# A change to a kernel

A Trainium2 kernel in raw Bass. Each change is traced through the code before it is run; then its result is given, and at the end why.

## The inputs

From the reference program:

~~~python
kernel_name = 'mk_flamingo_gated_d2_seqx_r8_933bc5'
~~~

The reference program's inputs, by name, type and shape:

~~~text
x: float32 [4, 256, 128]
ctx_2048: float32 [4, 256, 256]
mask_BxS2_fk1: float32 [4, 256]
mask_BxS2_if0: int32 [4, 256]
g_xattn: float32 [2]
g_ffn: float32 [2]
L0_xattn_W_src: float32 [256, 256]
L0_xattn_b_src: float32 [256]
L0_xattn_W_tgt: float32 [128, 128]
L0_xattn_b_tgt: float32 [128]
L0_xattn_W_out: float32 [128, 256]
L0_xattn_b_out: float32 [128]
L0_ffn_Wq: float32 [128, 1024]
L0_ffn_bq: float32 [1024]
L0_ffn_Wk: float32 [128, 1024]
L0_ffn_bk: float32 [1024]
L0_ffn_Wv: float32 [128, 1024]
L0_ffn_bv: float32 [1024]
L0_ffn_Wr: float32 [128, 16]
L0_ffn_br: float32 [16]
L0_ffn_Wo: float32 [256, 128]
L0_ffn_bo: float32 [128]
L1_xattn_W_in: float32 [128, 128]
L1_xattn_b_in: float32 [128]
L1_xattn_g_res: float32 [128]
L1_xattn_g_init: float32 [256]
L1_ffn_gate_w: float32 [8, 128]
L1_ffn_w1: float32 [8, 128, 128]
L1_ffn_b1: float32 [8, 128]
L1_ffn_w2: float32 [8, 128, 128]
L1_ffn_b2: float32 [8, 128]
L1_ffn_w3: float32 [8, 128, 128]
L1_ffn_b3: float32 [8, 128]
L1_ffn_sw1: float32 [256, 128]
L1_ffn_sw2: float32 [256, 128]
L1_ffn_sw3: float32 [128, 256]
~~~

## The kernel

This version passes the check below. Parts that the changes do not touch are left out, as marked.

~~~python
from contextlib import ExitStack
import concourse.bass as bass
from concourse import mybir
F32 = mybir.dt.float32
BF16 = mybir.dt.bfloat16
I32 = mybir.dt.int32
U32 = mybir.dt.uint32
ALU = mybir.AluOpType
ACT = mybir.ActivationFunctionType
AX = mybir.AxisListType
P = 128
B = 4
T = 256
TT = T // P
D = 128
DC = 256
CC = DC // P
H1, HD1 = 8, 16
QUADS, SETS = 4, 2
NH, NA, HD2 = 16, 4, 64
E = 8
HALVES = 2
EPS = 1e-5
MASKED = -1e30
ACT_RING, DVE_RING = 4, 4
ROW_BIAS = HD1
ROW_MAX = HD1 + 1
def uses(step):
    what, b, i = step
    if what == "pt2":
        return (1, 0) if i % 2 else (0, 1)
    return {
        "plan_a": (0, 1), "plan_b": (0, 1), "plan_c": (0, 1), "ktab": (0, 2), "depool": (0, 1),
        "masks": (1, 0), "kv": (0, 2), "q": (0, 1), "norm": (1, 0),
        "s1": (0, 4), "max1": (0, 1), "st1": (4, 0), "pv1": (1, 0), "heads1": (0, 1), "o1": (1, 0), "y1": (0, 1),
        "route": (0, 1), "qkv2": (3, 0), "s2": (2, 0), "pv2": (1, 0), "y2": (0, 1),
        "y3": (0, 1),
        "gate": (0, 1), "gate_t": (1, 0), "wide": (0, 4), "up": (1, 0), "down": (0, 1),
        "shared": (1, 1), "y4": (0, 1),
    }.get(what, (0, 0))
ORDER = """
stat:0.0 masks:0.0 stat:1.0 norm:1.0 norm:0.0 plan_a:0.0 masks:1.0 consts:0.0 q:0.0 kv:0.0 stat:2.0 s1:0.0
stat:3.0 s1:0.1 max1:0.0 q:1.0 plan_b:0.0 gates:0.0 u:0.0 st1:0.0 max1:0.1 kv:1.0 st1:0.1 s1:1.0 pv1:0.0
depool:0.0 pv1:0.1 masks:2.0 max1:1.0 heads1:0.0 base:0.0 s1:1.1 o1:0.0 y1:0.0 masks:3.0 st1:1.0 stat:0.1
norm:2.0 norm:0.1 depool:1.0 max1:1.1 plan_c:0.0 route:0.0 pv1:1.0 q:2.0 st1:1.1 kv:2.0 base:0.1 pv1:1.1
qkv2:0.0 heads1:1.0 s2:0.0 s2:0.1 s1:2.0 scale2:0.0 scale2:0.1 kv:3.0 pt2:0.0 o1:1.0 pt2:0.1 gather:0.0
pt2:0.2 depool:2.0 pt2:0.3 pv2:0.0 s1:2.1 pv2:0.1 max1:2.0 gather:1.0 y2:0.0 ktab:0.0 base:0.2 base:1.0 y1:1.0
stat:1.1 stat:0.2 gather:2.0 st1:2.0 norm:1.1 norm:3.0 norm:0.2 route:1.0 max1:2.1 q:3.0 y3:0.0 stat:0.3
st1:2.1 s1:3.0 pv1:2.0 qkv2:1.0 norm:0.3 s2:1.0 max1:3.0 s2:1.1 scale2:1.0 s1:3.1 pt2:1.0 scale2:1.1 gate:0.0
pv1:2.1 pt2:1.1 pt2:1.2 base:1.1 pt2:1.3 pv2:1.0 pv2:1.1 max1:3.1 heads1:2.0 y2:1.0 base:1.2 o1:2.0 depool:3.0
base:2.0 y1:2.0 stat:2.1 gate_t:0.0 stat:1.2 st1:3.0 norm:2.1 norm:1.2 route:2.0 st1:3.1 gather:3.0 y3:1.0
pv1:3.0 pv1:3.1 stat:1.3 wide:0.0 qkv2:2.0 s2:2.0 s2:2.1 norm:1.3 up:0.0 scale2:2.0 scale2:2.1 heads1:3.0
up:0.1 base:2.1 pt2:2.0 pt2:2.1 pt2:2.2 pt2:2.3 gate:1.0 pv2:2.0 down:0.0 down:0.1 pv2:2.1 o1:3.0 up:0.2
y2:2.0 base:2.2 up:0.3 base:3.0 stat:2.2 y1:3.0 up:0.4 stat:3.1 down:0.2 down:0.3 up:0.5 down:0.4 up:0.6
norm:3.1 gate_t:1.0 norm:2.2 down:0.5 route:3.0 up:0.7 wide:1.0 shared:0.0 down:0.6 up:1.0 up:1.1 y3:2.0
stat:2.3 down:0.7 qkv2:3.0 up:1.2 norm:2.3 s2:3.0 s2:3.1 down:1.0 down:1.1 base:3.1 scale2:3.0 gate:2.0 up:1.3
scale2:3.1 y4:0.0 pt2:3.0 up:1.4 down:1.2 shared:1.0 up:1.5 down:1.3 pt2:3.1 pt2:3.2 gate_t:2.0 down:1.4
up:1.6 pt2:3.3 up:1.7 wide:2.0 pv2:3.0 pv2:3.1 down:1.5 up:2.0 y2:3.0 stat:3.2 down:1.6 down:1.7 up:2.1
down:2.0 up:2.2 base:3.2 up:2.3 norm:3.2 down:2.1 down:2.2 down:2.3 y3:3.0 stat:3.3 shared:2.0 up:2.4 up:2.5
norm:3.3 down:2.4 up:2.6 gate:3.0 y4:1.0 down:2.5 shared:3.0 gate_t:3.0 down:2.6 up:2.7 wide:3.0 up:3.0
down:2.7 up:3.1 up:3.2 down:3.0 up:3.3 down:3.1 up:3.4 down:3.2 down:3.3 up:3.5 down:3.4 up:3.6 up:3.7
down:3.5 down:3.6 down:3.7 y4:2.0 y4:3.0
"""
def make_schedule():
    steps = []
    for word in ORDER.split():
        what, numbers = word.split(":")
        b, i = numbers.split(".")
        steps.append((what, int(b), int(i)))
    return steps
SCHEDULE = make_schedule()
ACT_AT, DVE_AT = {}, {}
# ... lines 73 to 75 left out
    ACT_AT[_step], DVE_AT[_step] = _act, _dve
    _act += uses(_step)[0]
    _dve += uses(_step)[1]
def order_of(name):
    return {step: n for n, step in enumerate(s for s in SCHEDULE if s[0] == name)}
STAT_AT, NORM_AT = order_of("stat"), order_of("norm")
NORMS = list(NORM_AT)
XN_BUFS = 4
EXPERT_BUFS = 3
XW_BUFS = 4
WARM_UP = 24
def expert(k):
    return ("down", k // E, k % E)
def columns(*fields):
    at, out = 0, {}
    for name, width in fields:
        out[name] = (at, at + width)
        at += width
    return out, at
PACK_A, PACK_A_W = columns(("wk", SETS * CC * P), ("bk", SETS), ("wq", SETS * P), ("bq", SETS),
                           ("wv", CC * D), ("bv", D), ("mask_col", B * TT))
MASK_ROWS = 65
PACK_C, PACK_C_W = columns(("ident", P), ("tri", P), ("ones", P), ("decay", 2 * P), ("position", T), ("row", 1))
PACK_B, PACK_B_W = columns(("wo_x", D), ("wo_u", D), ("b_out", D), ("wr", NH), ("br", NH),
                           ("wo2", 2 * D), ("bo", D), ("w_in", D), ("b_in", D), ("g_res", 1), ("g_init", D),
                           ("gates", 4))
PACK_E, PACK_E_W = columns(("gate", E), ("b1", E), ("b2", E), ("b3", E), ("sw1", HALVES * P), ("sw2", HALVES * P),
                           ("sw3", HALVES * D), ("w1", E * D), ("w3", E * D), ("w2", E * D))
GATE_ROWS = 3 * 32 + 2 * E
HEAD_W = 3 * (HD2 + 1)
def flamingo(nc, x, ctx_tok, ctx_feat, pack_a, pack_b, pack_c, pack_e, mask_sel, mask, lens,
             head_w, dp_rows, out):
    with ExitStack() as stack:
        def sb(name, shape, dt=F32):
            return stack.enter_context(nc.sbuf_tensor(name, shape, dt))
        def sem(name):
            return stack.enter_context(nc.semaphore(name))
# ... lines 113 to 125 left out
        def A(name):
            return wa[:, PACK_A[name][0]:PACK_A[name][1]]
        def W(name):
            return wb[:, PACK_B[name][0]:PACK_B[name][1]]
        def C(name):
            return wc[:, PACK_C[name][0]:PACK_C[name][1]]
        def X(name):
            return we[:, PACK_E[name][0]:PACK_E[name][1]]
        ident = C("ident")
# ... lines 135 to 139 left out
        masks = sb("masks", [P, B, 2, T])
        base = [sb(f"base{k}", [P, 2, TT, D]) for k in range(3)]
        silu_b1 = sb("silu_b1", [P, E])
        kd = sb("kd", [P, E])
        ktab = sb("ktab", [E, D])
        p2 = sb("p2", [P, 2, NA, TT, T])
# ... lines 146 to 170 left out
        mx = sb("mx", [P, 2, SETS, TT, P])
# ... lines 172 to 174 left out
        o1 = sb("o1", [P, TT, D])
# ... lines 176 to 190 left out
        sum2 = sb("sum2", [P, B, NA, TT])
        rec2 = sb("rec2", [P, B, NA, TT])
# ... lines 193 to 204 left out
        gpack = sb("gpack", [P, B, TT, P])
# ... lines 206 to 214 left out
        act_banks = [stack.enter_context(nc.psum_tensor(f"act_bank{i}", [P, 512], F32)) for i in range(ACT_RING)]
        dve_banks = [stack.enter_context(nc.psum_tensor(f"dve_bank{i}", [P, 512], F32)) for i in range(DVE_RING)]
        def abank(n):
            return act_banks[n % ACT_RING]
        def dbank(n):
            return dve_banks[n % DVE_RING]
        act_full, act_done = sem("act_full"), sem("act_done")
        dve_full, dve_done = sem("dve_full"), sem("dve_done")
        x_in = [sem(f"x_in{b}") for b in range(B)]
        cT_in = [sem(f"cT_in{b}") for b in range(B)]
        ctok_in = sem("ctok_in")
        mask_in, mask_sel_in, mask_rows_done = sem("mask_in"), sem("mask_sel_in"), sem("mask_rows_done")
        wa_in, ident_in, wc_in, wb_in, we_in = (sem("wa_in"), sem("ident_in"), sem("wc_in"), sem("wb_in"),
                                                sem("we_in"))
        lens_in, lens_cast = sem("lens_in"), sem("lens_cast")
        tanh_done = sem("tanh_done")
        gated_done = sem("gated_done")
        base_done = [sem(f"base_done{k}") for k in range(3)]
        rows_set, tables_set = sem("rows_set"), sem("tables_set")
        w_in_made = sem("w_in_made")
        stats_done = sem("stats_done")
        rstd_done = sem("rstd_done")
        xn_done = sem("xn_done")
        v1_done = sem("v1_done")
        v_ones = sem("v_ones")
        heads_done, head_rows_done = sem("heads_done"), sem("head_rows_done")
        head_in = [sem(f"head_in{b}") for b in range(B)]
        late_head_in = [sem(f"late_head_in{b}") for b in range(B)]
        bq8_done, b2h_done = sem("bq8_done"), sem("b2h_done")
        nm2_done = sem("nm2_done")
        rec2_done = sem("rec2_done")
        p2_scaled = sem("p2_scaled")
# ... lines 247 to 257 left out
        def tiles(t, b):
            return t[:, b * TT:(b + 1) * TT, :]
        def x_of(k, b):
            return tiles(resid[k], b)
        def load_x(queue, b):
            queue.dma_start(tiles(xs, b), x.rearrange("b (t p) d -> p (b t) d", p=P)[:, b * TT:(b + 1) * TT, :]
                            ).then_inc(x_in[b], 16)
        def load_ctx(queue, b):
            queue.dma_start(cT[:, b], ctx_feat.rearrange("(c p) (b t) -> p b c t", p=P, b=B)[:, b]
                            ).then_inc(cT_in[b], 16)
        def load_batch(queue, b):
            load_x(queue, b)
            load_ctx(queue, b)
        @block.sync
        def _(sp):
            sp.dma_start(wc[:, 0:P], pack_c[:, 0:P]).then_inc(ident_in, 16)
            load_x(sp, 0)
            sp.wait_ge(rows_set, 1)
            for r in (0, 32):
                sp.dma_start(mrow[r:r + 1, :], mask).then_inc(mask_in, 16)
            load_ctx(sp, 0)
            for step in SCHEDULE:
                what, b, i = step
                if what == "route":
                    if b >= 2:
                        sp.wait_ge(act_full, ACT_AT[("qkv2", b - 2, 0)] + 3)
                        sp.wait_ge(b2h_done, b - 1)
                        sp.wait_ge(bq8_done, b - 1)
                    sp.wait_ge(heads_done, b + 1)
                    for a in range(NA // 2):
                        h = sp.value_load(heads[0:1, b, a:a + 1], min_val=0, max_val=NH - 1)
                        sp.dma_start(w2h[:, b % 2, a].rearrange("p m d -> p (m d)"),
                                     head_w[bass.ds(h, 1)].rearrange("h p w -> (h p) w")).then_inc(head_in[b], 16)
                elif what == "depool":
                    sp.wait_ge(dve_done, DVE_AT[step] + 1)
                    sp.dma_start(dp_rows[b].rearrange("(n p) d -> p n d", p=P), tiles(dp, b)
                                 ).then_inc(dp_out[b], 16)
                elif what == "y4":
                    sp.wait_ge(dve_done, DVE_AT[step] + 1)
                    sp.dma_start(out.rearrange("b (t p) d -> p (b t) d", p=P)[:, b * TT:(b + 1) * TT, :],
                                 tiles(outs, b)).then_inc(out_done[b], 16)
            for b in range(B):
                sp.wait_ge(out_done[b], 16)
        @block.tensor
        def _(pe):
            def take_act(n):
                if n >= ACT_RING:
                    pe.wait_ge(act_done, n - ACT_RING + 1)
                return abank(n)
            def take_dve(n):
                if n >= DVE_RING:
                    pe.wait_ge(dve_done, n - DVE_RING + 1)
                return dbank(n)
            for step in SCHEDULE:
                what, b, i = step
                na, nd = ACT_AT[step], DVE_AT[step]
                if what == "masks":
                    bank = take_act(na)
                    if b == 0:
                        pe.wait_ge(ident_in, 16)
                        for k in range(WARM_UP):
                            pe.transpose(bank[:, 0:P], ident, ident)
                        pe.wait_ge(mask_sel_in, 16)
                        pe.wait_ge(mask_rows_done, 1)
                    for m in range(2):
                        mm = pe.matmul(bank[:, m * T:(m + 1) * T], msel[:, m * P:(m + 1) * P],
                                       mrow[:, b * T:(b + 1) * T], start=True, stop=True)
                    mm.then_inc(act_full, 1)
                elif what == "kv":
                    if b == 0:
                        pe.wait_ge(wa_in, 16)
# ... lines 329 to 334 left out
                                           start=(c == 0), stop=(c == CC - 1))
                    mm.then_inc(dve_full, 1)
                    bank = take_dve(nd + 1)
                    for t in range(TT):
                        for c in range(CC):
                            mm = pe.matmul(bank[:, t * D:(t + 1) * D], cT[:, b, c, t * P:(t + 1) * P],
                                           A("wv")[:, c * D:(c + 1) * D], start=(c == 0), stop=(c == CC - 1))
                    mm.then_inc(dve_full, 1)
                elif what == "norm":
                    if b == 0 and i == 0:
                        pe.wait_ge(ident_in, 16)
                    pe.wait_ge(xn_done, NORM_AT[step] + 1)
                    bank = take_act(na)
                    for t in range(TT):
                        mm = pe.transpose(bank[:, t * P:(t + 1) * P], xn[:, NORM_AT[step] % XN_BUFS, t, :], ident)
                    mm.then_inc(act_full, 1)
                elif what == "q":
                    if b == 0:
                        pe.wait_ge(wa_in, 16)
                    pe.wait_ge(act_done, ACT_AT[("norm", b, 0)] + 1)
                    bank = take_dve(nd)
                    for s in range(SETS):
# ... lines 357 to 376 left out
                elif what == "plan_c":
                    pe.wait_ge(dve_done, DVE_AT[("plan_b", 0, 0)] + 1)
                    bank = take_dve(nd)
                    pe.matmul(bank[:, 0:B], counts_w[:, 0, :], bound[:, 0, :], start=True, stop=True)
# ... lines 381 to 383 left out
                elif what == "ktab":
# ... lines 385 to 392 left out
                    bank = take_dve(nd + 1)
                    pe.transpose(bank[0:E, 0:D], kd[:], ident).then_inc(dve_full, 1)
                elif what == "depool":
                    pe.wait_ge(wc_in, 16)
# ... lines 397 to 402 left out
                elif what == "s1":
                    pe.wait_ge(dve_done, DVE_AT[("q", b, 0)] + 1)
                    pe.wait_ge(dve_done, DVE_AT[("kv", b, 0)] + 1)
                    banks = [take_dve(nd + j) for j in range(QUADS)]
                    for t in range(TT):
# ... lines 408 to 413 left out
                elif what == "max1":
                    pe.wait_ge(dve_done, DVE_AT[("s1", b, i)] + QUADS)
                    bank = take_dve(nd)
                    for t in range(TT):
                        mm = pe.transpose(bank[:, t * P:(t + 1) * P], mx[:, b % 2, i, t, :], ident)
                    mm.then_inc(dve_full, 1)
                elif what == "st1":
                    pe.wait_ge(dve_done, DVE_AT[("max1", b, i)] + 1)
                    banks = [take_act(na + j) for j in range(QUADS)]
                    for c in range(TT):
# ... lines 424 to 429 left out
                elif what == "pv1":
                    pe.wait_ge(v1_done, b + 1)
                    bank = take_act(na)
                    pe.wait_ge(act_done, ACT_AT[("st1", b, i)] + QUADS)
                    for c in range(TT):
                        for j in range(QUADS):
# ... lines 436 to 440 left out
                elif what == "heads1":
                    pe.wait_ge(act_done, ACT_AT[("pv1", b, 0)] + 1)
                    pe.wait_ge(act_done, ACT_AT[("pv1", b, 1)] + 1)
                    bank = take_dve(nd)
                    for t in range(TT):
# ... lines 446 to 449 left out
                elif what == "o1":
                    pe.wait_ge(dve_done, DVE_AT[("heads1", b, 0)] + 1)
                    bank = take_act(na)
                    for t in range(TT):
                        mm = pe.transpose(bank[:, t * P:(t + 1) * P], o1[:, t, :], ident)
                    mm.then_inc(act_full, 1)
                elif what == "y1":
                    if b == 0:
                        pe.wait_ge(wb_in, 16)
                    bank = take_dve(nd)
                    pe.wait_ge(act_done, ACT_AT[("o1", b, 0)] + 1)
                    for t in range(TT):
                        pe.matmul(bank[:, t * D:(t + 1) * D], xnT[0][:, b % 2, t * P:(t + 1) * P], W("wo_x"),
# ... lines 463 to 466 left out
                elif what == "route":
                    pe.wait_ge(act_done, ACT_AT[("norm", b, 1)] + 1)
                    bank = take_dve(nd)
                    pe.matmul(bank[:, 0:NH], xsum[:, b:b + 1].to_broadcast([P, P]), W("wr"), start=True, stop=True
                              ).then_inc(dve_full, 1)
                elif what == "qkv2":
                    pe.wait_ge(head_in[b], NA // 2 * 16)
                    pe.wait_ge(late_head_in[b], NA // 2 * 16)
                    for m in range(2):
                        bank = take_act(na + m)
# ... lines 477 to 486 left out
                elif what == "s2":
                    pe.wait_ge(act_done, ACT_AT[("qkv2", b, 0)] + 2)
                    banks = [take_act(na + j) for j in range(2)]
                    for t in range(TT):
# ... lines 491 to 496 left out
                elif what == "pt2":
                    pe.wait_ge(p2_scaled, NA * b + i + 1)
                    bank = take_act(na) if i % 2 else take_dve(nd)
                    for c in range(TT):
# ... lines 501 to 599 left out
        def _(act):
# ... lines 601 to 610 left out
            for step in SCHEDULE:
# ... lines 612 to 616 left out
                if what == "gates":
                    act.wait_ge(wb_in, 16)
                    act.activation(tg[:], W("gates"), ACT.Tanh).then_inc(tanh_done, 1)
                elif what == "ktab":
                    act.wait_ge(we_in, 16)
# ... lines 622 to 629 left out
                elif what == "norm":
                    if b >= 2:
                        if i == 0:
                            act.wait_ge(dve_full, DVE_AT[("y1", b - 2, 0)] + 1)
                        elif i == 1:
                            act.wait_ge(act_full, ACT_AT[("qkv2", b - 2, 0)] + 3)
                        elif i == 2:
                            act.wait_ge(dve_full, DVE_AT[("y3", b - 2, 0)] + 1)
                        else:
                            act.wait_ge(dve_full, DVE_AT[("shared", b - 2, 0)] + 1)
                            act.wait_ge(dve_done, DVE_AT[("wide", b - 2, 0)] + QUADS)
                    if i == 1:
                        act.activation(xnT[1][:, b % 2, :], bank[:, 0:T], ACT.Identity, accum_out=xsum[:, b:b + 1]
# ... lines 643 to 645 left out
                elif what == "masks":
                    act.copy(masks[:, b].rearrange("p m t -> p (m t)"), bank[:]).then_inc(act_done, 1)
                elif what == "st1":
                    for j in range(QUADS):
                        h = SETS * j + i
                        act.wait_ge(act_full, n + j + 1)
                        if b >= 1 and j == 0:
                            act.wait_ge(act_full, ACT_AT[("pv1", b - 1, i)] + 1)
                        act.activation(pT1[:, h].rearrange("p c t -> p (c t)"), abank(n + j)[:], ACT.Exp,
                                       scale=HD1 ** -0.5).then_inc(act_done, 1)
                elif what == "pv1":
                    if b >= 1:
                        act.wait_ge(dve_full, DVE_AT[("heads1", b - 1, 0)] + 1)
                    act.copy(oS[:, i, :], bank[:, 0:T]).then_inc(act_done, 1)
                elif what == "o1":
                    if b >= 1:
                        act.wait_ge(dve_full, DVE_AT[("y1", b - 1, 0)] + 1)
                    act.copy(oT1[:], bank[:, 0:T]).then_inc(act_done, 1)
                elif what == "qkv2":
                    act.wait_ge(head_in[b], NA // 2 * 16)
                    act.wait_ge(late_head_in[b], NA // 2 * 16)
                    for h in range(2):
                        lo = HD2 * h
# ... lines 669 to 677 left out
                    if b >= 2:
                        act.wait_ge(act_full, ACT_AT[("s2", b - 2, 1)] + 2)
                    for g in range(2):
                        ins = act.activation(q2[:, b % 2, g, :], abank(n)[:, g * T:(g + 1) * T], ACT.Identity,
# ... lines 682 to 690 left out
                    if b >= 2:
                        act.wait_ge(act_full, ACT_AT[("pv2", b - 2, 1)] + 1)
                    act.copy(v2[:, b % 2].rearrange("p t d -> p (t d)"), abank(n + 2)[:]).then_inc(act_done, 1)
                elif what == "s2":
                    for j in range(2):
                        a = 2 * i + j
                        act.wait_ge(act_full, n + j + 1)
                        act.wait_ge(nm2_done, NA * b + a + 1)
                        if b >= 2:
                            last = ("pt2", b - 2, a)
# ... lines 701 to 705 left out
                elif what == "pt2" and i % 2:
                    if b >= 1:
                        act.wait_ge(act_full, ACT_AT[("pv2", b - 1, i // 2)] + 1)
                    act.copy(pT2[:, i].rearrange("p c t -> p (c t)"), bank[:]).then_inc(act_done, 1)
                elif what == "pv2":
                    if b >= 1:
                        act.wait_ge(dve_full, DVE_AT[("y2", b - 1, 0)] + 1)
                    act.activation(oT2[:, i, :], bank[:, 0:T], ACT.Identity, bias=b2h[:, b, i, 1:2]
                                   ).then_inc(act_done, 1)
# ... lines 715 to 722 left out
                elif what == "up":
                    k = b * E + i
                    if k == 0:
                        act.wait_ge(act_full, ACT_AT[("masks", B - 1, 0)] + 1)
                    if k >= EXPERT_BUFS:
                        act.wait_ge(dve_done, DVE_AT[expert(k - EXPERT_BUFS)] + 1)
# ... lines 729 to 731 left out
                elif what == "shared":
                    if b >= 1:
                        act.wait_ge(dve_done, DVE_AT[("shared", b - 1, 0)] + 1)
                    act.activation(sg.rearrange("p c t -> p (c t)"), bank[:], ACT.Silu).then_inc(act_done, 1)
        @block.vector
        def _(dve):
            chained = [0]
            def link(ins):
                chained[0] += 1
                ins.then_inc(dve_chain, 1)
                dve.wait_ge(dve_chain, chained[0])
            dve.memset(mx[:], 0.0).then_inc(tables_set, 1)
            dve.memset(v1[:], 1.0).then_inc(v_ones, 1)
            link(dve.memset(negi[:], -100.0))
            def residual(k, b, bank):
                if k < 3:
                    dve.wait_ge(base_done[k], b + 1)
                before = base[k][:, b % 2] if k < 3 else x_of(3, b)
                after = x_of(k + 1, b) if k < 3 else tiles(outs, b)
                dve.scalar_tensor_tensor(out=after, in0=bank[:, 0:TT * D].rearrange("p (t d) -> p t d", t=TT),
                                         scalar=tg[:, k:k + 1], in1=before, op0=ALU.mult, op1=ALU.add
                                         ).then_inc(dve_done, 1)
            for step in SCHEDULE:
# ... lines 755 to 775 left out
                elif what == "norm":
                    k = NORM_AT[step]
                    dve.wait_ge(rstd_done, STAT_AT[("stat", b, i)] + 1)
                    if k >= XN_BUFS:
                        dve.wait_ge(act_full, ACT_AT[NORMS[k - XN_BUFS]] + 1)
# ... lines 781 to 785 left out
                elif what == "kv":
                    if b == 0:
                        dve.wait_ge(wa_in, 16)
                    dve.wait_ge(act_done, ACT_AT[("masks", b, 0)] + 1)
                    dve.wait_ge(dve_full, n + 1)
                    if b >= 2:
                        dve.wait_ge(act_full, ACT_AT[("st1", b - 2, 1)] + QUADS)
                    for s in range(SETS):
                        ins = dve.scalar_tensor_tensor(out=ks[:, b % 2, s, :], in0=bank[:, s * T:(s + 1) * T],
# ... lines 795 to 802 left out
                elif what == "q":
                    dve.wait_ge(act_done, ACT_AT[("masks", b, 0)] + 1)
                    if b >= 2:
                        dve.wait_ge(act_full, ACT_AT[("st1", b - 2, 1)] + QUADS)
                    for s in range(SETS):
                        ins = dve.scalar_tensor_tensor(out=qs[:, b % 2, s, :], in0=bank[:, s * T:(s + 1) * T],
# ... lines 809 to 835 left out
                elif what == "ktab":
# ... lines 837 to 839 left out
                    dve.wait_ge(dve_chain, chained[0])
                    dve.tensor_tensor(kd[:], kd[:], X("b3"), ALU.mult).then_inc(dve_done, 1)
                    dve.wait_ge(dve_full, n + 2)
                    dve.tensor_copy(ktab[:], dbank(n + 1)[0:E, 0:D]).then_inc(dve_done, 1)
                elif what == "u":
                    dve.wait_ge(wb_in, 16)
# ... lines 846 to 851 left out
                elif what == "depool":
                    if b == 0:
                        dve.wait_ge(gated_done, 1)
                    dve.scalar_tensor_tensor(out=tiles(dp, b), in0=bank[:, 0:TT * D].rearrange("p (t d) -> p t d", t=TT),
                                             scalar=tg[:, 2:3], in1=gated_bias[:, 2:3, :].to_broadcast([P, TT, D]),
                                             op0=ALU.mult, op1=ALU.add).then_inc(dve_done, 1)
                elif what == "consts":
                    dve.wait_ge(wb_in, 16)
                    dve.tensor_scalar(w_in_g[:], W("w_in"), W("g_res"), None, ALU.mult).then_inc(w_in_made, 1)
                elif what == "s1":
                    if b == 0 and i == 0:
                        dve.wait_ge(tables_set, 1)
                    if b >= 2:
                        dve.wait_ge(dve_full, DVE_AT[("max1", b - 2, i)] + 1)
                    for j in range(QUADS):
                        dve.wait_ge(dve_full, n + j + 1)
                        dve.tensor_reduce(mx[:, b % 2, i, :, 32 * j + ROW_MAX], dbank(n + j)[:].rearrange("p (t s) -> p t s", t=TT),
                                          AX.X, ALU.max).then_inc(dve_done, 1)
                elif what == "max1":
                    dve.tensor_tensor(qs[:, b % 2, i, :], bank[:, 0:T], qs[:, b % 2, i, :], ALU.add).then_inc(dve_done, 1)
                elif what == "heads1":
# ... lines 873 to 884 left out
                elif what == "route":
                    dve.scalar_tensor_tensor(out=rt[:, b, :], in0=bank[:, 0:NH], scalar=1.0 / T,
                                             in1=W("br"), op0=ALU.mult, op1=ALU.add).then_inc(dve_done, 1)
                    dve.wait_ge(dve_done, n + 1)
                    link(dve.max(top[:, b, :], rt[:, b, :]))
# ... lines 890 to 894 left out
                    dve.tensor_scalar(head_rows[:, b, :], sorti[:, b, NA // 2:NA], -float(P), C("row"), ALU.mult, ALU.add
                                      ).then_inc(head_rows_done, 1)
                elif what == "s2":
                    m = ACT_AT[step]
                    for j in range(2):
                        dve.wait_ge(act_full, m + j + 1)
                        dve.tensor_reduce(nm2[:, b, 2 * i + j, :], abank(m + j)[:].rearrange("p (t s) -> p t s", t=TT),
                                          AX.X, ALU.max, negate=True).then_inc(nm2_done, 1)
                elif what == "scale2":
                    dve.wait_ge(act_done, ACT_AT[("s2", b, i)] + 2)
                    dve.reciprocal(rec2[:, b, 2 * i:2 * i + 2], sum2[:, b, 2 * i:2 * i + 2]).then_inc(rec2_done, 1)
                elif what == "pt2" and i % 2 == 0:
                    if b >= 1:
                        dve.wait_ge(act_full, ACT_AT[("pv2", b - 1, i // 2)] + 1)
                    dve.tensor_copy(pT2[:, i].rearrange("p c t -> p (c t)"), bank[:]).then_inc(dve_done, 1)
                elif what == "gate":
                    dve.tensor_copy(lg[:, b].rearrange("p t e -> p (t e)"), bank[:, 0:TT * E]).then_inc(dve_done, 1)
                    dve.wait_ge(dve_done, n + 1)
                    for t in range(TT):
                        ins = dve.max(gtop[:, b, t, :], lg[:, b, t, :])
# ... lines 915 to 919 left out
                    link(ins)
                    link(dve.tensor_copy(gidf[:, b], gidx[:, b, :, 0:2]))
                    iota = C("position")[:, 0:E].unsqueeze(1).to_broadcast([P, TT, E])
                    for k, mask in enumerate((m1, m12)):
                        ins = dve.tensor_tensor(mask[:, b], iota, gidf[:, b, :, k:k + 1].to_broadcast([P, TT, E]),
                                                ALU.is_equal)
                    link(ins)
                    link(dve.tensor_tensor(m12[:, b], m12[:, b], m1[:, b], ALU.add))
                    if b == 0:
                        dve.wait_ge(tables_set, 2)
                    quarters = gpack[:, b].rearrange("p t (q e) -> p t q e", q=QUADS)
                    dve.tensor_scalar(quarters[:, :, 0, 0:E], m12[:, b], -1.0, None, ALU.add)
                    dve.wait_ge(gate_exp_done, b + 1)
                    link(dve.reciprocal(grec[:, b], gsum[:, b]))
                    for t in range(TT):
                        ins = dve.scalar_tensor_tensor(
                            out=quarters[:, t, :, E:2 * E], in0=gexp[:, b, t:t + 1, :].to_broadcast([P, QUADS, E]),
                            scalar=grec[:, b, t:t + 1], in1=m12[:, b, t:t + 1, :].to_broadcast([P, QUADS, E]),
                            op0=ALU.mult, op1=ALU.mult)
                    ins.then_inc(gpack_done, 1)
                elif what == "wide":
                    dve.wait_ge(act_done, ACT_AT[("norm", b, 3)] + 1)
                    for j in range(QUADS):
                        pair = b * E // 2 + j
                        if pair >= XW_BUFS:
                            dve.wait_ge(act_full, ACT_AT[("up", (pair - XW_BUFS) // 4, (pair - XW_BUFS) % 4 * 2 + 1)] + 1)
                        dve.wait_ge(dve_full, n + j + 1)
                        dve.tensor_tensor(xw[:, pair % XW_BUFS], xnT[3][:, b % 2, :].unsqueeze(1).to_broadcast([P, 2, T]),
                                          dbank(n + j)[:].rearrange("p (e t) -> p e t", e=2), ALU.mult).then_inc(dve_done, 1)
                elif what == "down":
                    k = b * E + i
                    dve.wait_ge(act_done, ACT_AT[("up", b, i)] + 1)
                    if k >= EXPERT_BUFS:
                        dve.wait_ge(prod_read, k - EXPERT_BUFS + 1)
                    dve.scalar_tensor_tensor(out=prod[:, k % EXPERT_BUFS, :], in0=bank[:, 0:T],
                                             scalar=X("b2")[:, i:i + 1], in1=hx[:, k % EXPERT_BUFS, 1, :],
                                             op0=ALU.add, op1=ALU.mult).then_inc(dve_done, 1)
                elif what == "shared":
                    dve.wait_ge(act_done, ACT_AT[step] + 1)
                    if b >= 2:
                        dve.wait_ge(dve_full, DVE_AT[("y4", b - 2, 0)] + 1)
                    dve.tensor_tensor(gs[:, b % 2].rearrange("p c t -> p (c t)"), bank[:],
                                      sg.rearrange("p c t -> p (c t)"), ALU.mult).then_inc(dve_done, 1)
        @block.gpsimd
        def _(pool):
            chained = [0]
            def link(ins):
                chained[0] += 1
                ins.then_inc(pool_chain, 1)
                pool.wait_ge(pool_chain, chained[0])
            link(pool.memset(mrow[:], 0.0))
            pool.memset(mrow[64:65, :], 1.0).then_inc(rows_set, 1)
            pool.wait_ge(rows_set, 1)
            pool.memset(gpack[:], 0.0).then_inc(tables_set, 1)
            link(pool.memset(half[:], -0.5))
            link(pool.memset(half8[:], -0.5))
            for step in SCHEDULE:
                what, b, i = step
                if what == "stat":
                    pool.wait_ge(stats_done, STAT_AT[step] + 1)
                    mul, add = (1.0 + EPS, EPS * EPS) if i == 2 else (1.0, EPS)
                    link(pool.tensor_scalar(veps[:, b, i, :], mv[:, b, i, :, 1], mul, add, ALU.mult, ALU.add))
                    pool.tensor_tensor(rstd[:, b, i, :], veps[:, b, i, :], half[:], ALU.pow).then_inc(rstd_done, 1)
                elif what == "base":
# ... lines 984 to 994 left out
                    else:
                        added = gated_bias[:, k:k + 1, :].to_broadcast([P, TT, D])
                    pool.tensor_tensor(base[k][:, b % 2], x_of(k, b), added, ALU.add).then_inc(base_done[k], 1)
                elif what == "kv":
                    pool.wait_ge(wa_in, 16)
                    pool.wait_ge(v_ones, 1)
                    pool.wait_ge(dve_done, DVE_AT[step] + 2)
                    if b >= 2:
                        pool.wait_ge(act_full, ACT_AT[("pv1", b - 2, 1)] + 1)
                    for t in range(TT):
                        ins = pool.tensor_scalar(v1[:, b % 2, t, :, 0, :],
# ... lines 1006 to 1018 left out
                elif what == "route":
                    if b >= 2:
                        pool.wait_ge(act_full, ACT_AT[("qkv2", b - 2, 0)] + 3)
                        pool.wait_ge(b2h_done, b - 1)
                        pool.wait_ge(bq8_done, b - 1)
# ... lines 1024 to 1030 left out
                elif what == "gather":
                    if b == 0:
                        pool.wait_ge(dve_done, DVE_AT[("plan_c", 0, 0)] + 1)
                    pool.wait_ge(dp_out[b], 16)
                    for t in range(TT):
                        m = b * TT + t
                        pool.indirect_dma_start(out=dpg[:, m, :], out_offset=None, in_=dp_rows[b],
                                                in_offset=bass.IndirectOffsetOnAxis(ap=plug[:, m:m + 1], axis=0)
                                                ).then_inc(dp_in[b], 16)
                elif what == "scale2":
                    pool.wait_ge(rec2_done, 2 * b + i + 1)
                    for a in (2 * i, 2 * i + 1):
                        for t in range(TT):
                            ins = pool.tensor_scalar(p2[:, b % 2, a, t, :], p2[:, b % 2, a, t, :], rec2[:, b, a, t:t + 1], 1.0,
                                                     ALU.mult, ALU.mult)
                        ins.then_inc(p2_scaled, 1)
                elif what == "down":
                    k = b * E + i
                    pool.wait_ge(dve_done, DVE_AT[step] + 1)
                    if i == 0:
                        if b >= 2:
                            pool.wait_ge(dve_full, DVE_AT[("y4", b - 2, 0)] + 1)
                        ins = pool.tensor_copy(yT[:, b % 2, :], prod[:, k % EXPERT_BUFS, :])
                    else:
                        pool.wait_ge(prod_read, k)
# ... lines 1056 to 1058 left out
def kernel(**inputs):
# ... lines 1060 to 1065 left out
    def rows(v):
        return np.broadcast_to(v.reshape(1, -1), (P, v.size))
    def stacked(w, n):
        return w.reshape(n, P, -1).transpose(1, 0, 2).reshape(P, -1)
    def pack(fields, width, **parts):
        packed = np.zeros((P, width), f)
        for name, (lo, hi) in fields.items():
            packed[:, lo:hi] = parts[name]
        return packed
    def quarters(w, s):
        out = np.zeros((w.shape[0], QUADS, 32), f)
        out[:, :, 0:HD1] = w.reshape(-1, QUADS, SETS, HD1)[:, :, s]
        return out
    def quarter_weights(w):
        return np.concatenate([stacked(quarters(w.T, s).reshape(-1, P), w.shape[1] // P) for s in range(SETS)], 1)
    def quarter_bias(v, extra):
        out = np.concatenate([quarters(v.reshape(1, -1), s) for s in range(SETS)])
        out[:, :, HD1:HD1 + len(extra)] = extra
        return out.reshape(SETS, P).T
# ... lines 1085 to 1111 left out
    def experts(w):
        return w.transpose(2, 0, 1).reshape(P, -1)
# ... lines 1114 to 1129 left out
    args = [nc.dram_tensor(name, v.shape, mybir.dt.from_np(v.dtype), kind="ExternalInput").ap()
            for name, v in arrays.items()]
    dp_rows = [nc.dram_tensor(f"depool_rows{b}", (T, D), F32, kind="Internal").ap() for b in range(B)]
    out = nc.dram_tensor("out_tokens", (B, T, D), F32, kind="ExternalOutput").ap()
# ... lines 1134 to 1137 left out
~~~

## The check

Each version is built for the chip and then run in the instruction-level simulator with its race detector on. The run must end, and the outputs must be finite and agree with the reference within bounds. A version can fail by a data race, a semaphore race, a deadlock, NaN or inf, wrong values, a read of memory that it has not written, or a refusal by the build. The simulator fills memory that was never written with NaN and refuses most reads of bytes that still belong to an earlier tile.

## Change 1, to the kernel above

~~~diff
--- before.py
+++ after.py
@@ -39,27 +39,28 @@
         "shared": (1, 1), "y4": (0, 1),
     }.get(what, (0, 0))
 ORDER = """
-stat:0.0 masks:0.0 stat:1.0 norm:1.0 norm:0.0 plan_a:0.0 masks:1.0 consts:0.0 q:0.0 kv:0.0 stat:2.0 s1:0.0
-stat:3.0 s1:0.1 max1:0.0 q:1.0 plan_b:0.0 gates:0.0 u:0.0 st1:0.0 max1:0.1 kv:1.0 st1:0.1 s1:1.0 pv1:0.0
-depool:0.0 pv1:0.1 masks:2.0 max1:1.0 heads1:0.0 base:0.0 s1:1.1 o1:0.0 y1:0.0 masks:3.0 st1:1.0 stat:0.1
-norm:2.0 norm:0.1 depool:1.0 max1:1.1 plan_c:0.0 route:0.0 pv1:1.0 q:2.0 st1:1.1 kv:2.0 base:0.1 pv1:1.1
-qkv2:0.0 heads1:1.0 s2:0.0 s2:0.1 s1:2.0 scale2:0.0 scale2:0.1 kv:3.0 pt2:0.0 o1:1.0 pt2:0.1 gather:0.0
-pt2:0.2 depool:2.0 pt2:0.3 pv2:0.0 s1:2.1 pv2:0.1 max1:2.0 gather:1.0 y2:0.0 ktab:0.0 base:0.2 base:1.0 y1:1.0
-stat:1.1 stat:0.2 gather:2.0 st1:2.0 norm:1.1 norm:3.0 norm:0.2 route:1.0 max1:2.1 q:3.0 y3:0.0 stat:0.3
-st1:2.1 s1:3.0 pv1:2.0 qkv2:1.0 norm:0.3 s2:1.0 max1:3.0 s2:1.1 scale2:1.0 s1:3.1 pt2:1.0 scale2:1.1 gate:0.0
-pv1:2.1 pt2:1.1 pt2:1.2 base:1.1 pt2:1.3 pv2:1.0 pv2:1.1 max1:3.1 heads1:2.0 y2:1.0 base:1.2 o1:2.0 depool:3.0
-base:2.0 y1:2.0 stat:2.1 gate_t:0.0 stat:1.2 st1:3.0 norm:2.1 norm:1.2 route:2.0 st1:3.1 gather:3.0 y3:1.0
-pv1:3.0 pv1:3.1 stat:1.3 wide:0.0 qkv2:2.0 s2:2.0 s2:2.1 norm:1.3 up:0.0 scale2:2.0 scale2:2.1 heads1:3.0
-up:0.1 base:2.1 pt2:2.0 pt2:2.1 pt2:2.2 pt2:2.3 gate:1.0 pv2:2.0 down:0.0 down:0.1 pv2:2.1 o1:3.0 up:0.2
-y2:2.0 base:2.2 up:0.3 base:3.0 stat:2.2 y1:3.0 up:0.4 stat:3.1 down:0.2 down:0.3 up:0.5 down:0.4 up:0.6
-norm:3.1 gate_t:1.0 norm:2.2 down:0.5 route:3.0 up:0.7 wide:1.0 shared:0.0 down:0.6 up:1.0 up:1.1 y3:2.0
-stat:2.3 down:0.7 qkv2:3.0 up:1.2 norm:2.3 s2:3.0 s2:3.1 down:1.0 down:1.1 base:3.1 scale2:3.0 gate:2.0 up:1.3
-scale2:3.1 y4:0.0 pt2:3.0 up:1.4 down:1.2 shared:1.0 up:1.5 down:1.3 pt2:3.1 pt2:3.2 gate_t:2.0 down:1.4
-up:1.6 pt2:3.3 up:1.7 wide:2.0 pv2:3.0 pv2:3.1 down:1.5 up:2.0 y2:3.0 stat:3.2 down:1.6 down:1.7 up:2.1
-down:2.0 up:2.2 base:3.2 up:2.3 norm:3.2 down:2.1 down:2.2 down:2.3 y3:3.0 stat:3.3 shared:2.0 up:2.4 up:2.5
-norm:3.3 down:2.4 up:2.6 gate:3.0 y4:1.0 down:2.5 shared:3.0 gate_t:3.0 down:2.6 up:2.7 wide:3.0 up:3.0
-down:2.7 up:3.1 up:3.2 down:3.0 up:3.3 down:3.1 up:3.4 down:3.2 down:3.3 up:3.5 down:3.4 up:3.6 up:3.7
-down:3.5 down:3.6 down:3.7 y4:2.0 y4:3.0
+masks:0.0 kv:0.0 stat:0.0 norm:0.0 q:0.0 gates:0.0 consts:0.0 plan_a:0.0 plan_b:0.0 plan_c:0.0 u:0.0
+depool:0.0 depool:1.0 depool:2.0 depool:3.0 gather:0.0 gather:1.0 gather:2.0 gather:3.0 ktab:0.0 base:0.0
+s1:0.0 s1:0.1 max1:0.0 st1:0.0 max1:0.1 st1:0.1 pv1:0.0 pv1:0.1 heads1:0.0 o1:0.0 y1:0.0 stat:0.1 norm:0.1
+base:0.1 route:0.0 qkv2:0.0 s2:0.0 scale2:0.0 scale2:0.1 s2:0.1 scale2:0.2 scale2:0.3 pt2:0.0 pt2:0.1 pv2:0.0
+pt2:0.2 pt2:0.3 pv2:0.1 y2:0.0 stat:0.2 norm:0.2 base:0.2 y3:0.0 stat:0.3 norm:0.3 gate:0.0 gate_t:0.0
+shared:0.0 wide:0.0 up:0.0 down:0.0 up:0.1 down:0.1 up:0.2 down:0.2 up:0.3 down:0.3 up:0.4 down:0.4 up:0.5
+down:0.5 up:0.6 down:0.6 up:0.7 down:0.7 y4:0.0 masks:1.0 kv:1.0 stat:1.0 norm:1.0 q:1.0 base:1.0 s1:1.0
+s1:1.1 max1:1.0 st1:1.0 max1:1.1 st1:1.1 pv1:1.0 pv1:1.1 heads1:1.0 o1:1.0 y1:1.0 stat:1.1 norm:1.1 base:1.1
+route:1.0 qkv2:1.0 s2:1.0 scale2:1.0 scale2:1.1 s2:1.1 scale2:1.2 scale2:1.3 pt2:1.0 pt2:1.1 pv2:1.0 pt2:1.2
+pt2:1.3 pv2:1.1 y2:1.0 stat:1.2 norm:1.2 base:1.2 y3:1.0 stat:1.3 norm:1.3 gate:1.0 gate_t:1.0 shared:1.0
+wide:1.0 up:1.0 down:1.0 up:1.1 down:1.1 up:1.2 down:1.2 up:1.3 down:1.3 up:1.4 down:1.4 up:1.5 down:1.5
+up:1.6 down:1.6 up:1.7 down:1.7 y4:1.0 masks:2.0 kv:2.0 stat:2.0 norm:2.0 q:2.0 base:2.0 s1:2.0 s1:2.1
+max1:2.0 st1:2.0 max1:2.1 st1:2.1 pv1:2.0 pv1:2.1 heads1:2.0 o1:2.0 y1:2.0 stat:2.1 norm:2.1 base:2.1
+route:2.0 qkv2:2.0 s2:2.0 scale2:2.0 scale2:2.1 s2:2.1 scale2:2.2 scale2:2.3 pt2:2.0 pt2:2.1 pv2:2.0 pt2:2.2
+pt2:2.3 pv2:2.1 y2:2.0 stat:2.2 norm:2.2 base:2.2 y3:2.0 stat:2.3 norm:2.3 gate:2.0 gate_t:2.0 shared:2.0
+wide:2.0 up:2.0 down:2.0 up:2.1 down:2.1 up:2.2 down:2.2 up:2.3 down:2.3 up:2.4 down:2.4 up:2.5 down:2.5
+up:2.6 down:2.6 up:2.7 down:2.7 y4:2.0 masks:3.0 kv:3.0 stat:3.0 norm:3.0 q:3.0 base:3.0 s1:3.0 s1:3.1
+max1:3.0 st1:3.0 max1:3.1 st1:3.1 pv1:3.0 pv1:3.1 heads1:3.0 o1:3.0 y1:3.0 stat:3.1 norm:3.1 base:3.1
+route:3.0 qkv2:3.0 s2:3.0 scale2:3.0 scale2:3.1 s2:3.1 scale2:3.2 scale2:3.3 pt2:3.0 pt2:3.1 pv2:3.0 pt2:3.2
+pt2:3.3 pv2:3.1 y2:3.0 stat:3.2 norm:3.2 base:3.2 y3:3.0 stat:3.3 norm:3.3 gate:3.0 gate_t:3.0 shared:3.0
+wide:3.0 up:3.0 down:3.0 up:3.1 down:3.1 up:3.2 down:3.2 up:3.3 down:3.3 up:3.4 down:3.4 up:3.5 down:3.5
+up:3.6 down:3.6 up:3.7 down:3.7 y4:3.0
 """
 def make_schedule():
     steps = []
@@ -83,7 +84,7 @@
 XN_BUFS = 4
 EXPERT_BUFS = 3
 XW_BUFS = 4
-WARM_UP = 24
+WARM_UP = 16
 def expert(k):
     return ("down", k // E, k % E)
 def columns(*fields):
@@ -230,7 +231,7 @@
         tanh_done = sem("tanh_done")
         gated_done = sem("gated_done")
         base_done = [sem(f"base_done{k}") for k in range(3)]
-        rows_set, tables_set = sem("rows_set"), sem("tables_set")
+        rows_set, mx_set, gpack_set = sem("rows_set"), sem("mx_set"), sem("gpack_set")
         w_in_made = sem("w_in_made")
         stats_done = sem("stats_done")
         rstd_done = sem("rstd_done")
@@ -270,8 +271,8 @@
             load_ctx(queue, b)
         @block.sync
         def _(sp):
+            load_x(sp, 0)
             sp.dma_start(wc[:, 0:P], pack_c[:, 0:P]).then_inc(ident_in, 16)
-            load_x(sp, 0)
             sp.wait_ge(rows_set, 1)
             for r in (0, 32):
                 sp.dma_start(mrow[r:r + 1, :], mask).then_inc(mask_in, 16)
@@ -314,9 +315,9 @@
                 if what == "masks":
                     bank = take_act(na)
                     if b == 0:
-                        pe.wait_ge(ident_in, 16)
+                        pe.wait_ge(mx_set, 1)
                         for k in range(WARM_UP):
-                            pe.transpose(bank[:, 0:P], ident, ident)
+                            pe.matmul(bank[:, 0:P], mx[:, 0, 0, 0, :], mx[:, 0, 0, 1, :], start=True, stop=True)
                         pe.wait_ge(mask_sel_in, 16)
                         pe.wait_ge(mask_rows_done, 1)
                     for m in range(2):
@@ -343,8 +344,8 @@
                 elif what == "norm":
                     if b == 0 and i == 0:
                         pe.wait_ge(ident_in, 16)
+                    bank = take_act(na)
                     pe.wait_ge(xn_done, NORM_AT[step] + 1)
-                    bank = take_act(na)
                     for t in range(TT):
                         mm = pe.transpose(bank[:, t * P:(t + 1) * P], xn[:, NORM_AT[step] % XN_BUFS, t, :], ident)
                     mm.then_inc(act_full, 1)
@@ -740,7 +741,7 @@
                 chained[0] += 1
                 ins.then_inc(dve_chain, 1)
                 dve.wait_ge(dve_chain, chained[0])
-            dve.memset(mx[:], 0.0).then_inc(tables_set, 1)
+            dve.memset(mx[:], 0.0).then_inc(mx_set, 1)
             dve.memset(v1[:], 1.0).then_inc(v_ones, 1)
             link(dve.memset(negi[:], -100.0))
             def residual(k, b, bank):
@@ -860,7 +861,7 @@
                     dve.tensor_scalar(w_in_g[:], W("w_in"), W("g_res"), None, ALU.mult).then_inc(w_in_made, 1)
                 elif what == "s1":
                     if b == 0 and i == 0:
-                        dve.wait_ge(tables_set, 1)
+                        dve.wait_ge(mx_set, 1)
                     if b >= 2:
                         dve.wait_ge(dve_full, DVE_AT[("max1", b - 2, i)] + 1)
                     for j in range(QUADS):
@@ -901,8 +902,8 @@
                         dve.tensor_reduce(nm2[:, b, 2 * i + j, :], abank(m + j)[:].rearrange("p (t s) -> p t s", t=TT),
                                           AX.X, ALU.max, negate=True).then_inc(nm2_done, 1)
                 elif what == "scale2":
-                    dve.wait_ge(act_done, ACT_AT[("s2", b, i)] + 2)
-                    dve.reciprocal(rec2[:, b, 2 * i:2 * i + 2], sum2[:, b, 2 * i:2 * i + 2]).then_inc(rec2_done, 1)
+                    dve.wait_ge(act_done, ACT_AT[("s2", b, i // 2)] + i % 2 + 1)
+                    dve.reciprocal(rec2[:, b, i], sum2[:, b, i]).then_inc(rec2_done, 1)
                 elif what == "pt2" and i % 2 == 0:
                     if b >= 1:
                         dve.wait_ge(act_full, ACT_AT[("pv2", b - 1, i // 2)] + 1)
@@ -926,7 +927,7 @@
                     link(ins)
                     link(dve.tensor_tensor(m12[:, b], m12[:, b], m1[:, b], ALU.add))
                     if b == 0:
-                        dve.wait_ge(tables_set, 2)
+                        dve.wait_ge(gpack_set, 1)
                     quarters = gpack[:, b].rearrange("p t (q e) -> p t q e", q=QUADS)
                     dve.tensor_scalar(quarters[:, :, 0, 0:E], m12[:, b], -1.0, None, ALU.add)
                     dve.wait_ge(gate_exp_done, b + 1)
@@ -970,7 +971,7 @@
             link(pool.memset(mrow[:], 0.0))
             pool.memset(mrow[64:65, :], 1.0).then_inc(rows_set, 1)
             pool.wait_ge(rows_set, 1)
-            pool.memset(gpack[:], 0.0).then_inc(tables_set, 1)
+            pool.memset(gpack[:], 0.0).then_inc(gpack_set, 1)
             link(pool.memset(half[:], -0.5))
             link(pool.memset(half8[:], -0.5))
             for step in SCHEDULE:
@@ -1038,12 +1039,11 @@
                                                 in_offset=bass.IndirectOffsetOnAxis(ap=plug[:, m:m + 1], axis=0)
                                                 ).then_inc(dp_in[b], 16)
                 elif what == "scale2":
-                    pool.wait_ge(rec2_done, 2 * b + i + 1)
-                    for a in (2 * i, 2 * i + 1):
-                        for t in range(TT):
-                            ins = pool.tensor_scalar(p2[:, b % 2, a, t, :], p2[:, b % 2, a, t, :], rec2[:, b, a, t:t + 1], 1.0,
-                                                     ALU.mult, ALU.mult)
-                        ins.then_inc(p2_scaled, 1)
+                    pool.wait_ge(rec2_done, NA * b + i + 1)
+                    for t in range(TT):
+                        ins = pool.tensor_scalar(p2[:, b % 2, i, t, :], p2[:, b % 2, i, t, :], rec2[:, b, i, t:t + 1], 1.0,
+                                                 ALU.mult, ALU.mult)
+                    ins.then_inc(p2_scaled, 1)
                 elif what == "down":
                     k = b * E + i
                     pool.wait_ge(dve_done, DVE_AT[step] + 1)
~~~

### Trace

1. The hunks, in order.
   - ORDER: the interleaved list becomes one batch after another. `masks:1.0`, `masks:2.0` and `masks:3.0` now open batches 1, 2 and 3. `scale2` has four steps per batch instead of two. This alters ACT_AT, DVE_AT, STAT_AT and NORM_AT values.
   - WARM_UP goes from 24 to 16.
   - Semaphores: `tables_set` becomes `mx_set` and `gpack_set`.
   - sync: `load_x(sp, 0)` goes ahead of the ident load.
   - PE masks: the warm-up becomes a matmul on `mx`, behind `mx_set`. The `ident_in` wait there is dropped.
   - PE norm: `take_act` moves ahead of the `xn_done` wait.
   - DVE: the `mx` memset increments `mx_set`, s1 waits on it, and gate waits on `gpack_set`.
   - scale2 on DVE and Pool: one head per step, touching `rec2`, `sum2`, `p2`, `rec2_done` and `p2_scaled`.

2. Warm-up operands. `mx` is [P, 2, SETS, TT, P], so `mx[:, 0, 0, 0, :]` and `mx[:, 0, 0, 1, :]` are both [128, 128] fp32 in SBUF, and the output is `bank[:, 0:P]` in one PSUM bank. These are legal for TensorE. DVE zeroes `mx` and increments `mx_set` to 1 on that memset, and PE waits for 1, so the bytes are written before they are read. Could the later s1 reduce overwrite `mx` during a warm-up read? It waits for `dve_full` of s1 banks, and the PE matmuls behind those come later in program order. The Trainium skill's TensorE page states that matmuls start and end in program order. That wait closes it.

3. The dropped `ident_in` wait. The first reader of `ident` on PE is now `norm:0.0`, which keeps `if b == 0 and i == 0: pe.wait_ge(ident_in, 16)`. In the new ORDER `norm:0.0` is the first norm, ahead of `max1:0.0` and `o1:0.0`. On PE only masks and kv precede it, and the printed part of kv does not use `ident`. Closed by that line.

4. The split semaphores. `mx_set` has one increment, from the DVE memset, and waits for 1. `gpack_set` has one, from Pool, with a wait for 1 in gate when b == 0. Each wait can be met only by its own increment. The split avoids the ambiguity that PE's new wait for 1 would have on a shared counter.

5. scale2 counts. DVE for (b, i) waits for `ACT_AT[("s2", b, i // 2)] + i % 2 + 1`.
   - i = 0: s2 step 0, first bank.
   - i = 1: s2 step 0, second bank.
   - i = 3: s2 step 1, second bank.

   `rec2[:, b, i]` is [P, TT], as is `sum2[:, b, i]`. Each reciprocal increments `rec2_done` once, four per batch, and Pool waits for `NA * b + i + 1`: 1 at b=0 i=0, 8 at b=1 i=3, 16 at b=3 i=3. Pool increments `p2_scaled` once per head, and PE pt2 waits for `NA * b + i + 1`. Each pt2 step follows its scale2 step in ORDER. The counts agree.

6. Ring indices under the new ORDER. Counting ACT uses in batch 0:
   - masks 0, norm.0 1, st1 2 to 9, pv1 10 and 11, o1 12, norm.1 13, qkv2 14 to 16, s2 17 to 20;
   - pt2.1 21, pv2.0 22, pt2.3 23, pv2.1 24, norm.2 25, norm.3 26, gate_t 27, shared 28, up 29 to 36.

   Batch 0 uses 37 entries. Each later batch has the same set of ACT-consuming steps, so masks:1.0 is 37, masks:2.0 is 74 and masks:3.0 is 111.

7. Is any wait written for the old order, where a later batch's step came early? Waits with `b - 1` or `b - 2` look backwards, so batch order suits them. The ACT code of up has one that looks forward in batch number:
   `if k == 0: act.wait_ge(act_full, ACT_AT[("masks", B - 1, 0)] + 1)`.
   With B = 4 this names `masks:3.0`. In the old ORDER `masks:3.0` comes in the second row, far ahead of `up:0.0`, so the wait was already met. The diff leaves these lines alone. Now ACT at `up:0.0` (n = 29) waits for `act_full >= 112`.

8. Can `act_full` reach 112 while ACT stands there? `act_full` is raised on the PE matmuls and transposes that fill ACT banks. PE takes banks through `pe.wait_ge(act_done, n - ACT_RING + 1)`. With ACT stopped before finishing entry 29, `act_done` can be at most 29 (entries 0 to 28). PE passes `take_act(n)` only for n - 3 <= 29, so n = 32 at most, and `act_full` is at most 33. `masks:3.0` is entry 111 and needs `act_done >= 108`. ACT needs 112 from PE, and PE needs ACT's own later completions. Neither can move.

9. Could another engine break the cycle? The printed `act_done` increments for masks, st1, pv1, o1, qkv2's v2 copy, pt2 and pv2 sit on ACT instructions, and DVE and Pool wait for ACT's results: DVE `down` waits for `act_done` of up. No printed instruction on DVE, Pool or sync raises `act_full`. The left-out lines (partly left out: kernel) hold the middle of PE and ACT, but the increments follow the ring convention of one per bank. An unseen extra raise of `act_full` would break the ring counts, which the printed take and wait lines fix.

10. Would the run stop sooner, before `up:0.0`? `gather:0.0` to `gather:3.0` on Pool wait for `dp_out[b]`, fed by sync after `depool` on DVE. All four depool steps precede the gathers and every `route`, so sync reaches them in order. Depool on DVE at b = 0 needs `gated_done`, whose step `gates:0.0` and its tanh come earlier. Those inner lines are partly left out. Nothing printed blocks there.

11. The norm and sync reorders. `take_act` before `xn_done` only swaps two waits on PE, and both must hold before the transposes. For `norm:0.0`, n = 1 is below 4, so no ring wait is emitted. For later norms the ring wait depends on earlier ACT entries, which do not depend on this transpose. The sync swap has each load incrementing its own semaphore (`x_in[0]`, `ident_in`), and no count is shared. Neither matters to order.

12. Weighing. The warm-up, the semaphore split and scale2 hold on their printed lines. The new ORDER leaves ACT's `up:0.0` waiting for the fill of `masks:3.0`, entry 111, while PE can pass at most entry 32. This needs no unlucky timing and is met on every schedule, provided batch 0 gets as far as up; anything earlier that blocked would also be a stop. No race or bad value is established before it. The forecast is a deadlock in which ACT and PE wait on each other.

Verdict before the run: it deadlocks (chance of passing: 2 in 100).

### Result

The version deadlocked.

~~~text
DeadlockException: Deadlock detected!
simulate(): machine quiescent with 12 timeline(s) still parked — deadlock:
  Core 0: PE waits for ACT, ACT waits for PE.
  Core 0: PE is stuck at I-537 (EventSemaphore, just before kernel.py:572): act_done (Sem101) is 29 and must be >= 30. ACT I-1662 (Activation, kernel.py:731) would add 1, but comes 1 instruction after I-1661, where ACT is stuck; 118 more instructions would add to it.
  Core 0: ACT is stuck at I-1661 (Activation, kernel.py:730): act_full (Sem100) is 30 and must be >= 112. PE I-542 (Matmult, kernel.py:567) would add 1, but comes 4 instructions after I-537, where PE is stuck; 117 more instructions would add to it.
  Core 0: SP is stuck at I-96 (DMACopy, kernel.py:298): dve_done (Sem103) is 35 and must be >= 44. DVE I-2287 (TensorScalarPtr, kernel.py:955) would add 1, but comes 1 instruct
~~~

## Why change 1 failed

Another version passed the same check. Against the failing version (the hunks that bear on the fault; 3 others are left out):

~~~diff
--- before.py
+++ after.py
@@ -39,28 +39,27 @@
         "shared": (1, 1), "y4": (0, 1),
     }.get(what, (0, 0))
 ORDER = """
-masks:0.0 kv:0.0 stat:0.0 norm:0.0 q:0.0 gates:0.0 consts:0.0 plan_a:0.0 plan_b:0.0 plan_c:0.0 u:0.0
-depool:0.0 depool:1.0 depool:2.0 depool:3.0 gather:0.0 gather:1.0 gather:2.0 gather:3.0 ktab:0.0 base:0.0
-s1:0.0 s1:0.1 max1:0.0 st1:0.0 max1:0.1 st1:0.1 pv1:0.0 pv1:0.1 heads1:0.0 o1:0.0 y1:0.0 stat:0.1 norm:0.1
-base:0.1 route:0.0 qkv2:0.0 s2:0.0 scale2:0.0 scale2:0.1 s2:0.1 scale2:0.2 scale2:0.3 pt2:0.0 pt2:0.1 pv2:0.0
-pt2:0.2 pt2:0.3 pv2:0.1 y2:0.0 stat:0.2 norm:0.2 base:0.2 y3:0.0 stat:0.3 norm:0.3 gate:0.0 gate_t:0.0
-shared:0.0 wide:0.0 up:0.0 down:0.0 up:0.1 down:0.1 up:0.2 down:0.2 up:0.3 down:0.3 up:0.4 down:0.4 up:0.5
-down:0.5 up:0.6 down:0.6 up:0.7 down:0.7 y4:0.0 masks:1.0 kv:1.0 stat:1.0 norm:1.0 q:1.0 base:1.0 s1:1.0
-s1:1.1 max1:1.0 st1:1.0 max1:1.1 st1:1.1 pv1:1.0 pv1:1.1 heads1:1.0 o1:1.0 y1:1.0 stat:1.1 norm:1.1 base:1.1
-route:1.0 qkv2:1.0 s2:1.0 scale2:1.0 scale2:1.1 s2:1.1 scale2:1.2 scale2:1.3 pt2:1.0 pt2:1.1 pv2:1.0 pt2:1.2
-pt2:1.3 pv2:1.1 y2:1.0 stat:1.2 norm:1.2 base:1.2 y3:1.0 stat:1.3 norm:1.3 gate:1.0 gate_t:1.0 shared:1.0
-wide:1.0 up:1.0 down:1.0 up:1.1 down:1.1 up:1.2 down:1.2 up:1.3 down:1.3 up:1.4 down:1.4 up:1.5 down:1.5
-up:1.6 down:1.6 up:1.7 down:1.7 y4:1.0 masks:2.0 kv:2.0 stat:2.0 norm:2.0 q:2.0 base:2.0 s1:2.0 s1:2.1
-max1:2.0 st1:2.0 max1:2.1 st1:2.1 pv1:2.0 pv1:2.1 heads1:2.0 o1:2.0 y1:2.0 stat:2.1 norm:2.1 base:2.1
-route:2.0 qkv2:2.0 s2:2.0 scale2:2.0 scale2:2.1 s2:2.1 scale2:2.2 scale2:2.3 pt2:2.0 pt2:2.1 pv2:2.0 pt2:2.2
-pt2:2.3 pv2:2.1 y2:2.0 stat:2.2 norm:2.2 base:2.2 y3:2.0 stat:2.3 norm:2.3 gate:2.0 gate_t:2.0 shared:2.0
-wide:2.0 up:2.0 down:2.0 up:2.1 down:2.1 up:2.2 down:2.2 up:2.3 down:2.3 up:2.4 down:2.4 up:2.5 down:2.5
-up:2.6 down:2.6 up:2.7 down:2.7 y4:2.0 masks:3.0 kv:3.0 stat:3.0 norm:3.0 q:3.0 base:3.0 s1:3.0 s1:3.1
-max1:3.0 st1:3.0 max1:3.1 st1:3.1 pv1:3.0 pv1:3.1 heads1:3.0 o1:3.0 y1:3.0 stat:3.1 norm:3.1 base:3.1
-route:3.0 qkv2:3.0 s2:3.0 scale2:3.0 scale2:3.1 s2:3.1 scale2:3.2 scale2:3.3 pt2:3.0 pt2:3.1 pv2:3.0 pt2:3.2
-pt2:3.3 pv2:3.1 y2:3.0 stat:3.2 norm:3.2 base:3.2 y3:3.0 stat:3.3 norm:3.3 gate:3.0 gate_t:3.0 shared:3.0
-wide:3.0 up:3.0 down:3.0 up:3.1 down:3.1 up:3.2 down:3.2 up:3.3 down:3.3 up:3.4 down:3.4 up:3.5 down:3.5
-up:3.6 down:3.6 up:3.7 down:3.7 y4:3.0
+stat:0.0 masks:0.0 stat:1.0 norm:1.0 norm:0.0 plan_a:0.0 masks:1.0 consts:0.0 q:0.0 kv:0.0 stat:2.0 s1:0.0
+stat:3.0 s1:0.1 max1:0.0 q:1.0 plan_b:0.0 gates:0.0 u:0.0 st1:0.0 max1:0.1 kv:1.0 st1:0.1 s1:1.0 pv1:0.0
+depool:0.0 pv1:0.1 masks:2.0 max1:1.0 heads1:0.0 base:0.0 s1:1.1 o1:0.0 y1:0.0 masks:3.0 st1:1.0 stat:0.1
+norm:2.0 norm:0.1 depool:1.0 max1:1.1 plan_c:0.0 route:0.0 pv1:1.0 q:2.0 st1:1.1 kv:2.0 base:0.1 pv1:1.1
+qkv2:0.0 heads1:1.0 s2:0.0 s2:0.1 s1:2.0 scale2:0.0 scale2:0.1 kv:3.0 pt2:0.0 o1:1.0 pt2:0.1 gather:0.0
+pt2:0.2 depool:2.0 pt2:0.3 pv2:0.0 s1:2.1 pv2:0.1 max1:2.0 gather:1.0 y2:0.0 ktab:0.0 base:0.2 base:1.0 y1:1.0
+stat:1.1 stat:0.2 gather:2.0 st1:2.0 norm:1.1 norm:3.0 norm:0.2 route:1.0 max1:2.1 q:3.0 y3:0.0 stat:0.3
+st1:2.1 s1:3.0 pv1:2.0 qkv2:1.0 norm:0.3 s2:1.0 max1:3.0 s2:1.1 scale2:1.0 s1:3.1 pt2:1.0 scale2:1.1 gate:0.0
+pv1:2.1 pt2:1.1 pt2:1.2 base:1.1 pt2:1.3 pv2:1.0 pv2:1.1 max1:3.1 heads1:2.0 y2:1.0 base:1.2 o1:2.0 depool:3.0
+base:2.0 y1:2.0 stat:2.1 gate_t:0.0 stat:1.2 st1:3.0 norm:2.1 norm:1.2 route:2.0 st1:3.1 gather:3.0 y3:1.0
+pv1:3.0 pv1:3.1 stat:1.3 wide:0.0 qkv2:2.0 s2:2.0 s2:2.1 norm:1.3 up:0.0 scale2:2.0 scale2:2.1 heads1:3.0
+up:0.1 base:2.1 pt2:2.0 pt2:2.1 pt2:2.2 pt2:2.3 gate:1.0 pv2:2.0 down:0.0 down:0.1 pv2:2.1 o1:3.0 up:0.2
+y2:2.0 base:2.2 up:0.3 base:3.0 stat:2.2 y1:3.0 up:0.4 stat:3.1 down:0.2 down:0.3 up:0.5 down:0.4 up:0.6
+norm:3.1 gate_t:1.0 norm:2.2 down:0.5 route:3.0 up:0.7 wide:1.0 shared:0.0 down:0.6 up:1.0 up:1.1 y3:2.0
+stat:2.3 down:0.7 qkv2:3.0 up:1.2 norm:2.3 s2:3.0 s2:3.1 down:1.0 down:1.1 base:3.1 scale2:3.0 gate:2.0 up:1.3
+scale2:3.1 y4:0.0 pt2:3.0 up:1.4 down:1.2 shared:1.0 up:1.5 down:1.3 pt2:3.1 pt2:3.2 gate_t:2.0 down:1.4
+up:1.6 pt2:3.3 up:1.7 wide:2.0 pv2:3.0 pv2:3.1 down:1.5 up:2.0 y2:3.0 stat:3.2 down:1.6 down:1.7 up:2.1
+down:2.0 up:2.2 base:3.2 up:2.3 norm:3.2 down:2.1 down:2.2 down:2.3 y3:3.0 stat:3.3 shared:2.0 up:2.4 up:2.5
+norm:3.3 down:2.4 up:2.6 gate:3.0 y4:1.0 down:2.5 shared:3.0 gate_t:3.0 down:2.6 up:2.7 wide:3.0 up:3.0
+down:2.7 up:3.1 up:3.2 down:3.0 up:3.3 down:3.1 up:3.4 down:3.2 down:3.3 up:3.5 down:3.4 up:3.6 up:3.7
+down:3.5 down:3.6 down:3.7 y4:2.0 y4:3.0
 """
 def make_schedule():
     steps = []
~~~

ACT's `up` branch holds `if k == 0: act.wait_ge(act_full, ACT_AT[("masks", B - 1, 0)] + 1)`. With B = 4 it names `masks:3.0`. The new ORDER runs batch by batch at 37 ACT entries each, so `masks:3.0` is entry 3 × 37 = 111 and the wait asks for 112, the number in the message. `up:0.0` is entry 29.

ACT stops there with `act_full` at 30 and `act_done` at 29. PE fills `up:0.0`, then needs `act_done` of 30. That is likely `down:0.0` waiting for ACT's `up:0.0` result, since a ring wait for 30 would belong to entry 33 and `act_full` would stand higher. PE must go on to reach `masks:3.0`, so the cycle closes. SP is a follower: `y4:0.0` needs `dve_done` of 44, while DVE stands at 35, entry `down:0.0`.

The wait also stands in the passing kernel, where `masks:3.0` comes well before `up:0.0`. Restoring ORDER (hunk 1) removes this fault. It would not do alone on the failing version: the old list has two `scale2` steps per batch, so it also needs the `scale2` code that handles two heads per step, and an `ident_in` wait on PE ahead of `norm:1.0`, which that list puts before `norm:0.0`.

The rule comes from the code and the message: each engine runs its stream in order, and only later PE instructions raise `act_full`. A chip would hang too: the Trainium skill's page on hangs lists an unsatisfiable set of semaphore waits as a cause (not run).

The trace in hindsight. The forecast was right. Step 7 decided it and step 6's numbers hold: 29, 37, 111, wait for 112. Step 7 is false in "in the second row": `masks:3.0` stands in the third row of the old ORDER, still ahead of `up:0.0`. Step 8's "at most 33" is a ring bound that holds, but PE stopped earlier, with `act_full` at 30, likely in `down:0.0`.

Step 9 leaned on left-out lines; the message bears it out: the next `act_full` increment comes after PE's stuck instruction, and the total is that of one raise per bank, 30 + 1 + 117 = 148 = 4 × 37. Step 10's link to `gated_done` also rested on left-out lines; the run reached `up:0.0`, so nothing blocked earlier.

To carry over. When a schedule list is reordered, evaluate each untouched wait that names a fixed step, such as the last batch's `masks`, and check that the producing engine can reach that step without the waiting engine's later work.
